# A change to a kernel

A Trainium2 kernel in Tile. Each change is traced through the code before it is run; then its result is given, and at the end why.

## The inputs

From the reference program:

~~~python
kernel_name = 'mk_gnn_resnorm_d1_gnn_r8_36cd62'
_drawn_inputs = setup_inputs
def setup_inputs(seed: int=0):
    np.random.seed(seed)
    _w = jnp.asarray
    def _rec_inputs():
        import jax
        import jax.numpy as jnp
        _gk = jax.random.key(seed)
        x = -0.000202 + 1 * jax.random.normal(jax.random.fold_in(_gk, 1), (12500, 128), jnp.float32)
        _s = jax.random.randint(jax.random.fold_in(_gk, 2), (100000,), 0, 12500, jnp.int32)
        _d = jax.random.randint(jax.random.fold_in(_gk, 3), (100000,), 0, 12500, jnp.int32)
        _loop = jnp.arange(12500, dtype=jnp.int32)
        src = jnp.concatenate([_s, _d, _loop])
        dst = jnp.concatenate([_d, _s, _loop])
        _o = jnp.argsort(dst, stable=True)
        src = src[_o]
        dst = dst[_o]
        edge_attr_128 = -4.21973e-05 + 0.999841 * jax.random.normal(jax.random.fold_in(_gk, 11), (212500, 128), jnp.float32)
        return (x, src, dst, edge_attr_128)
    x, src, dst, edge_attr_128 = _rec_inputs()
    def _L0_gnn_setup():
        import jax, jax.numpy as jnp
        import numpy as np
        NUM_HEADS = 8
        BN_EPS = 1e-05
        ATTN_EPS = 1e-06
        key = jax.random.key(seed)
        N, E, D = (6250, 75000, 128)
        ks = jax.random.split(key, 7)
        s = 1.0 / np.sqrt(D).astype(np.float32)
        return {'x': jax.random.normal(ks[0], (N, D), jnp.float32), 'edge_attr': jax.random.normal(ks[1], (E, D), jnp.float32), 'WQ': jax.random.normal(ks[2], (D, D), jnp.float32) * s, 'WK': jax.random.normal(ks[3], (D, D), jnp.float32) * s, 'WV': jax.random.normal(ks[4], (D, D), jnp.float32) * s, 'WE': jax.random.normal(ks[5], (D, D), jnp.float32) * s, 'bn_gamma': jnp.ones((D,), jnp.float32), 'bn_beta': jnp.zeros((D,), jnp.float32), 'edge_index': jax.random.randint(ks[6], (2, E), 0, N, dtype=jnp.int32)}
    _L0_gnn_all = _L0_gnn_setup()
    _L0_gnn_in = {k: v for k, v in _L0_gnn_all.items() if k in ('WQ', 'WK', 'WV', 'WE', 'bn_gamma', 'bn_beta')}
    del _L0_gnn_all
    return {'x': x, 'src': src, 'dst': dst, 'edge_attr_128': edge_attr_128, 'L0_gnn_WQ': _L0_gnn_in['WQ'], 'L0_gnn_WK': _L0_gnn_in['WK'], 'L0_gnn_WV': _L0_gnn_in['WV'], 'L0_gnn_WE': _L0_gnn_in['WE'], 'L0_gnn_bn_gamma': _L0_gnn_in['bn_gamma'], 'L0_gnn_bn_beta': _L0_gnn_in['bn_beta']}
def setup_inputs(seed=0):
    import zlib
    import numpy as np
    out = dict(_drawn_inputs(seed))
    spreads = {'L0_gnn_bn_gamma': (1.0, 0.2), 'L0_gnn_bn_beta': (0.0, 0.1)}
    factors = {}
    for name, (base, spread) in spreads.items():
        noise = np.random.default_rng([zlib.crc32(name.encode()), seed]).standard_normal(out[name].shape)
        drawn = base * np.exp(spread * noise) if base else spread * noise
        out[name] = jnp.asarray(drawn.astype(out[name].dtype))
    for name, factor in factors.items():
        out[name] = (out[name] * factor).astype(out[name].dtype)
    return out
~~~

## The kernel

This version passes the check below.

~~~python
from contextlib import ExitStack
import concourse.bass as bass
import concourse.tile as tile
from concourse import mybir
from concourse.bass import ds
from concourse._compat import with_exitstack
F32 = mybir.dt.float32
BF16 = mybir.dt.bfloat16
I32 = mybir.dt.int32
AF = mybir.ActivationFunctionType
OP = mybir.AluOpType
AX = mybir.AxisListType
ET = mybir.EngineType
P = 128
H = 8
DH = 16
W = P + H
G = 8
U = 4
WN = 64
CH = 512
NSLOT = 8
NX = 8
EARLY = 4
RUN = 64
ROWS = 8
FIRST_ROW = 5
ROW_LAG = 3
LAST = [3, 2]
def plan(N, T):
    n, r = divmod(T - sum(LAST), U)
    sizes = [U] * n + [r] * (r > 0) + list(LAST)
    assert n > 1 and len(sizes) % 2 == 0
    starts = [sum(sizes[:g]) for g in range(len(sizes))]
    cuts = list(range(0, N - 64, CH)) + [N - 64, N]
    due = {}
    thr = [0.0] * len(sizes)
    for j, c in enumerate(cuts[1:]):
        need = (c + (64 if c < N - CH else 24)) * T
        g = next((g for g, t in enumerate(starts) if t * N >= need), None)
        if g is not None:
            due.setdefault(g, []).append(j)
            thr[g] = float(c)
    return sizes, starts, cuts, due, thr
def row_groups(sizes):
    span = P // ROWS + ROW_LAG
    return [2 * g for g in range(max(FIRST_ROW + span, NX), sizes.count(U) // 2, P // ROWS)]
@with_exitstack
def gnn_kernel(
    ctx: ExitStack,
    tc: tile.TileContext,
    x: bass.AP,
    xT: bass.AP,
    src: bass.AP,
    rsrc: bass.AP,
    dst: bass.AP,
    dstb: bass.AP,
    eaT: bass.AP,
    wq: bass.AP,
    wk: bass.AP,
    wv: bass.AP,
    we: bass.AP,
    gamma: bass.AP,
    beta: bass.AP,
    thr: bass.AP,
    out: bass.AP,
    slow_only: bool = False,
):
    nc = tc.nc
    N, D = out.shape
    T = src.shape[1]
    NW = dstb.shape[1]
    usizes, ustarts, cuts, due, _ = plan(N, T)
    NG = NW // 2
    sizes = [usizes[2 * g] + usizes[2 * g + 1] for g in range(NG)]
    starts = [ustarts[2 * g] for g in range(NG)]
    NCH = len(cuts) - 1
    assert D == P and NW == len(usizes)
    ctx.enter_context(tc.manual_schedule())
    consts = ctx.enter_context(tc.tile_pool(name="consts", bufs=1))
    dram = ctx.enter_context(tc.tile_pool(name="dram", bufs=1, space=bass.MemoryType.DRAM))
    rows = ctx.enter_context(tc.tile_pool(name="rows", bufs=1))
    lps = ExitStack()
    wp = lps.enter_context(tc.tile_pool(name="work", bufs=2))
    psp = lps.enter_context(tc.tile_pool(name="psum", bufs=1, space=bass.MemoryType.PSUM))
    kvd = dram.tile([N, 2 * P], F32, name="kvd")
    relT = dram.tile([T, P], BF16, name="relT")
    small_ps = psp.tile([P, 4, P], F32, name="ps_m", bufs=1)
    sum_ps = psp.tile([P, 4 * P], F32, name="ps_a", bufs=1)
    iota_ps = sum_ps[:, W:W + P]
    def exp_ps(g):
        c = W + P + (g % 2) * G * H
        return sum_ps[:, c:c + G * H].rearrange("p (t h) -> p t h", h=H)
    nxg = min(NX, sum(k == G for k in sizes))
    srcs = consts.tile([P, T], I32, name="srcs")
    nc.scalar.dma_start(srcs[:, :nxg * G], src[:, :nxg * G])
    w_kv = consts.tile([P, 2 * P], F32, name="w_kv")
    nc.sync.dma_start(w_kv[:, :P], wk)
    nc.sync.dma_start(w_kv[:, P:], wv)
    hx = consts.tile([P, N + P], F32, name="hx")
    cut = RUN * U
    loaded = [0]
    def load_xT(upto):
        while loaded[0] < min(upto, N):
            c = loaded[0]
            n = min(512 if c < 1024 else 1024, N - c)
            nc.sync.dma_start(hx[:, c:c + n], xT[:, c:c + n])
            loaded[0] += n
    load_xT(1024)
    base_i = consts.tile([P, NW], I32, name="base_i")
    rel_i = consts.tile([P, T], I32, name="rel_i")
    rel = rel_i.bitcast(F32)
    w_q = consts.tile([P, P], F32, name="w_q")
    w_e = consts.tile([P, P], F32, name="w_e")
    gb = consts.tile([P, 2], F32, name="gb")
    def load_rest():
        nc.scalar.dma_start(base_i, bass.AP(tensor=dstb.tensor, offset=dstb.offset, ap=[[0, P], [1, NW]]))
        nc.scalar.dma_start(rel_i[:, :cut], dst[:, :cut])
        nc.scalar.dma_start(row_ids, rsrc)
        nc.scalar.dma_start(w_q, wq)
        nc.scalar.dma_start(w_e, we)
        nc.scalar.dma_start(srcs[:, nxg * G:cut], src[:, nxg * G:cut])
    def load_last():
        nc.scalar.dma_start(rel_i[:, cut:], dst[:, cut:])
        nc.scalar.dma_start(srcs[:, cut:], src[:, cut:])
        nc.scalar.dma_start(gb[:, 0:1], gamma)
        nc.scalar.dma_start(gb[:, 1:2], beta)
    io_i = wp.tile([P, 4, P], I32, name="xt", bufs=2)[:, 0, :]
    nc.gpsimd.iota(io_i, pattern=[[1, P]], base=0, channel_multiplier=0)
    pi_i = consts.tile([P, 1], I32, name="pi_i")
    nc.gpsimd.iota(pi_i, pattern=[[0, 1]], base=0, channel_multiplier=1)
    iota = consts.tile([P, P], F32, name="iota")
    nc.vector.tensor_copy(iota, io_i)
    nc.vector.tensor_copy(iota_ps, io_i)
    piota = consts.tile([P, 1], F32, name="piota")
    nc.vector.tensor_copy(piota, pi_i)
    ident = consts.tile([P, P], F32, name="ident")
    nc.vector.tensor_scalar(ident, iota, piota, None, op0=OP.is_equal)
    wiota = consts.tile([P, 1], F32, name="wiota")
    nc.vector.tensor_copy(wiota[:WN], piota[:WN])
    nc.vector.tensor_scalar(wiota[WN:], piota[WN:], float(-WN), None, op0=OP.add)
    cent = consts.tile([P, P], F32, name="cent")
    nc.vector.tensor_scalar(cent, ident, -1.0 / P, None, op0=OP.add)
    ones = consts.tile([P, 1], F32, name="ones")
    nc.vector.memset(ones, 1.0)
    ones_row = consts.tile([1, P], F32, name="ones_row")
    nc.vector.memset(ones_row, 1.0)
    eps = consts.tile([P, 1], F32, name="eps")
    nc.vector.memset(eps, 1e-5)
    nc.vector.memset(hx[:, N:], 0.0)
    stats = consts.tile([P, NCH, 6], F32, name="stats")
    KV, XG, SLOT, PAIR = {}, {}, {}, {}
    free = list(range(NSLOT))
    pending = list(range(nxg, NG))
    table = [False]
    steady = [False]
    def slot(i):
        return rows.tile([P, 2 * G * P], F32, name=f"slot{i}")
    def kv_view(g, t):
        SLOT[g] = t[0]
        v = t[1].rearrange("p (g d) -> p g d", d=2 * P)
        KV[g] = lambda a, b, c, n=P: (v[:, a:b, c:c + n] if g not in by_row or b < G else
                                      by_row[g][:, :, c:c + n])
    def gather(out, table, e):
        return nc.gpsimd.indirect_dma_start(out=out, out_offset=None, in_=table,
                                            in_offset=bass.IndirectOffsetOnAxis(ap=srcs[:, e:e + 1], axis=0))
    queued = []
    def pace(step):
        if queued:
            f, *a = queued.pop(0)
            tc.add_manual_dep(f(*a).ins, step.ins.name,
                              mybir.DependencyInfo(mybir.DependencyClass.Sync, mybir.DependencyReason.DATA),
                              reason="pace")
    by_row = {w // 2: None for w in row_groups(usizes)}
    fill = {}
    for k, g in enumerate(by_row):
        for i in range(P // ROWS):
            fill[g - ROW_LAG - P // ROWS + i] = (g, k, i)
    row_ids = consts.tile([P // ROWS, len(by_row) * ROWS], I32, name="row_ids")
    def parts(g, a, b):
        return [(a, b - 1), (b - 1, b)] if g in by_row and b == G else [(a, b)]
    def fetch_rows(g, k, i):
        if i == 0:
            by_row[g] = rows.tile([P, 1, 2 * P], F32, name="byrow", bufs=2)
        _, ids = nc.values_load_multi_w_load_instructions(
            row_ids[i:i + 1, k * ROWS:(k + 1) * ROWS], engines=(ET.SP,), min_val=0, max_val=N - 1,
            skip_runtime_bounds_check_because="node ids")
        for p, r in enumerate(ids, i * ROWS):
            nc.sync.dma_start(by_row[g][p:p + 1, 0, :], kvd[ds(r, 1), :])
    def load_kv():
        while free and pending and table[0]:
            g = pending.pop(0)
            i = free.pop(0)
            kv_view(g, (i, slot(i)))
            for j in range(sizes[g] - (g in by_row)):
                queued.append((gather, KV[g](j, j + 1, 0, 2 * P).rearrange("p a d -> p (a d)"), kvd,
                               starts[g] + j))
            while len(queued) > (G - 1 if steady[0] else 0):
                f, *a = queued.pop(0)
                f(*a)
    for g in range(nxg):
        if g % 2 == 0:
            PAIR[g // 2] = free.pop(0)
            t = slot(PAIR[g // 2])
        XG[g] = t[:, (g % 2) * G * P:(g % 2 + 1) * G * P].rearrange("p (g d) -> p g d", d=P)
        for j in range(G):
            queued.append((gather, XG[g][:, j, :], x, g * G + j))
    for _ in range(11):
        f, *a = queued.pop(0)
        f(*a)
    turn = [0]
    def evac(o, i, act=None):
        turn[0] += 1
        if act or (act is None and turn[0] % 2):
            return nc.scalar.activation(o, i, AF.Copy)
        return nc.vector.tensor_copy(o, i)
    def wide():
        t = psp.tile([P, 4, P], F32, name=("ps_e", "ps_q")[turn[0] % 2], bufs=2)
        return t.rearrange("p (a b) d -> p a (b d)", b=2)
    def turned():
        return psp.tile([P, 4, P], F32, name="ps_t", bufs=2)
    XT = {}
    def turn_x(g, a, act=None):
        XT[g, a] = wp.tile([P, 4, P], F32, name="xt", bufs=2)
        ps = turned()
        for j in range(4):
            nc.tensor.transpose(ps[:, j, :], XG[g][:, a + j, :], ident)
        evac(XT[g, a], ps, act)
    def project(g, a, ps_kv, act=None):
        for c in (0, 2):
            ps = ps_kv()
            for j in (0, 1):
                nc.tensor.matmul(ps[:, j, :], XT[g, a][:, c + j, :], w_kv, start=True, stop=True)
            evac(KV[g](a + c, a + c + 2, 0, 2 * P), ps, act)
        if a and (g % 2 or g == nxg - 1):
            free.append(PAIR[g // 2])
            load_kv()
    def within(f, g):
        if 0 <= g < NG:
            f(g)
    runs = []
    for w, k in enumerate(usizes):
        if runs and runs[-1][2] == k and runs[-1][1] - runs[-1][0] < RUN:
            runs[-1][1] = w + 1
        else:
            runs.append([w, w + 1, k])
    def vw(a, r):
        return a[:, ustarts[r[0]]:ustarts[r[0]] + (r[1] - r[0]) * r[2]].rearrange("p (g k) -> p g k", k=r[2])
    def bc(a, r):
        return a[:, r[0]:r[1], None].to_broadcast([P, r[1] - r[0], r[2]])
    base_f = consts.tile([P, NW], F32, name="base_f")
    lim = consts.tile([P, NW], F32, name="lim")
    keep = consts.tile([P, NG], F32, name="keep")
    carry = consts.tile([P, NG], F32, name="carry")
    def locate():
        nc.vector.tensor_copy(base_f, base_i)
        nc.vector.tensor_sub(lim[:, :NW - 1], base_f[:, 1:], base_f[:, :NW - 1])
        nc.vector.memset(lim[:, NW - 1:], float(P))
        of = lim.rearrange("p (g h) -> p g h", h=2)
        for h in (0, 1):
            r = slice(h * WN, (h + 1) * WN)
            nc.vector.tensor_scalar(keep[r], of[r, :, h], wiota[r], None, op0=OP.is_gt)
            nc.vector.tensor_scalar(carry[r], of[r, :, h], wiota[r], None, op0=OP.is_equal)
        nc.vector.tensor_scalar(lim, lim, WN - 0.5, None, op0=OP.min)
    def place(r):
        nc.vector.tensor_copy(vw(rel, r), vw(rel_i, r))
        nc.vector.tensor_tensor(vw(rel, r), vw(rel, r), bc(base_f, r), op=OP.subtract)
        end = ustarts[r[0]] + (r[1] - r[0]) * r[2]
        for t in range(ustarts[r[0]], end, P):
            n = min(P, end - t)
            ps = small_ps[:, 3, :]
            nc.tensor.transpose(ps[:n], rel[:, t:t + n], ident)
            row = wp.tile([P, P], BF16, name="relrow", bufs=2)
            nc.vector.tensor_copy(row[:n], ps[:n])
            nc.scalar.dma_start(relT[t:t + n, :], row[:n])
    RB = {}
    def load_rel(g):
        RB[g] = wp.tile([P, U * P], BF16, name="rb", bufs=3)
        for h in (0, 1):
            t, n = ustarts[2 * g + h], usizes[2 * g + h]
            nc.sync.dma_start(RB[g][h * WN:(h + 1) * WN, :n * P],
                              bass.AP(tensor=relT.tensor, offset=relT.offset + t * P, ap=[[0, WN], [1, n * P]]))
    mv = consts.tile([P, 2], F32, name="mv")
    ab = consts.tile([P, 2], F32, name="ab")
    def norm_factors():
        nc.vector.bn_aggr(mv, stats)
        nc.scalar.activation(ab[:, 0:1], mv[:, 1:2], AF.Sqrt, bias=eps)
        nc.vector.reciprocal(ab[:, 0:1], ab[:, 0:1])
        nc.vector.tensor_mul(ab[:, 0:1], ab[:, 0:1], gb[:, 0:1])
        nc.vector.tensor_mul(ab[:, 1:2], ab[:, 0:1], mv[:, 0:1])
        nc.vector.tensor_sub(ab[:, 1:2], gb[:, 1:2], ab[:, 1:2])
    warm = consts.tile([P, 1], F32, name="warm")
    bad = consts.tile([P, len(runs) + 1], F32, name="bad")
    bad_i = consts.tile([1, 1], I32, name="bad_i")
    def check(i):
        if i < len(runs):
            tmp = wp.tile([P, 4, P], F32, name="xt", bufs=2).rearrange("p a b -> p (a b)")[:, :RUN * U] \
                .rearrange("p (g k) -> p g k", k=U)
            r = runs[i]
            v = tmp[:, :r[1] - r[0], :r[2]]
            nc.vector.tensor_tensor(v, vw(rel, r), bc(lim, r), op=OP.is_gt)
            nc.vector.scalar_tensor_tensor(v, vw(rel, r), 0.0, v, op0=OP.is_lt, op1=OP.add,
                                           accum_out=bad[:, i:i + 1])
        elif i == len(runs):
            t, thr_s = (wp.tile([P, 4, P], F32, name="xt", bufs=2).rearrange("p a b -> p (a b)")[0:1, :NW]
                        for _ in range(2))
            assert NW <= 4 * P
            nc.sync.dma_start(thr_s, thr)
            nc.vector.memset(bad[:, i:], 0.0)
            nc.vector.tensor_tensor(t, base_f[0:1, :], thr_s, op=OP.is_lt)
            nc.vector.tensor_reduce(bad[0:1, i:], t, axis=AX.X, op=OP.add)
        elif i == len(runs) + 1:
            t = wp.tile([P, 1], F32, name="bad1", bufs=1)
            nc.vector.tensor_reduce(t, bad, axis=AX.X, op=OP.add)
            if slow_only:
                nc.vector.memset(t, 1.0)
            ps = small_ps[:, 3, :]
            nc.tensor.matmul(ps[0:1, 0:1], t, ones, start=True, stop=True)
            nc.vector.tensor_copy(bad_i, ps[0:1, 0:1])
    B4 = 4 * P
    NY = -(-N // B4)
    XR = {}
    todo = list(range(NY))
    def width(i):
        return min(B4, N - i * B4)
    def load_x():
        t = slot(free.pop(0))
        for k in range(4):
            if todo:
                i = todo.pop(0)
                XR[i] = t[:, k * B4:(k + 1) * B4]
                nc.sync.dma_start(XR[i][:, :width(i)], xT[:, i * B4:i * B4 + width(i)])
    EA, OH, OT, Q3, XW, BASE, MSG, QE, OS, AT, AGG, WT, PW = ({} for _ in range(13))
    def nt(g):
        return sizes[g]
    def halves(g):
        return [(0, usizes[2 * g]), (usizes[2 * g], nt(g))]
    def load(g):
        n = nt(g)
        EA[g] = wp.tile([P, G, P], F32, name="ea", bufs=3)
        nc.sync.dma_start(EA[g][:, :n, :].rearrange("p a b -> p (a b)"),
                          eaT[:, starts[g] * P:(starts[g] + n) * P])
    def project_main(g):
        half = [rows.tile([P, 4, 2 * P], F32, name="t", bufs=4) for _ in range(2)]
        KV[g] = lambda a, b, c, n=P: half[a // 4][:, a % 4:a % 4 + b - a, c:c + n]
        turn_x(g, 0, True)
        turn_x(g, 4, True)
        yield
        for a in (0, 4):
            project(g, a, lambda: turned().rearrange("p (a b) d -> p a (b d)", b=2), True)
            yield
    def q_window(g):
        _, BASE[g] = nc.values_load_multi_w_load_instructions(
            base_i[0:1, 2 * g:2 * g + 2], engines=(ET.Activation,), min_val=0, max_val=N,
            skip_runtime_bounds_check_because="node ids")
        XW[g] = wp.tile([P, P], F32, name="xw", bufs=7)
        for h in (0, 1):
            nc.scalar.activation(XW[g][:, h * WN:(h + 1) * WN], hx[:, ds(BASE[g][h], WN)], AF.Copy)
    def onehot(g):
        n, m = usizes[2 * g], usizes[2 * g + 1]
        t = wp.tile([P, U * P + U * WN], F32, name="oh", bufs=2)
        one = t[:, :n * P].rearrange("p (a b) -> p a b", b=P)
        two = t[:, U * P:U * P + m * WN].rearrange("p (a b) -> p a b", b=WN)
        OH[g] = [one[:, j, :] for j in range(n)] + [two[:, j, :] for j in range(m)]
        r = rel[:, starts[g]:starts[g] + nt(g)]
        nc.vector.tensor_tensor(one, iota_ps[:, None, :].to_broadcast([P, n, P]),
                                r[:, :n, None].to_broadcast([P, n, P]), op=OP.is_equal)
        nc.vector.tensor_scalar(one[:, :, WN], r[:, :n], lim[:, 2 * g:2 * g + 1], None, op0=OP.is_equal)
        pace(nc.vector.tensor_tensor(two, iota_ps[:, None, :WN].to_broadcast([P, m, WN]),
                                     r[:, n:, None].to_broadcast([P, m, WN]), op=OP.is_equal))
    def turned_onehot(g):
        OT[g] = wp.tile([P, U * P], BF16, name="ot", bufs=2)
        if usizes[2 * g] == usizes[2 * g + 1] == U:
            nc.vector.tensor_scalar(OT[g], RB[g], wiota, None, op0=OP.is_equal)
        else:
            for h in (0, 1):
                r, m = slice(h * WN, (h + 1) * WN), usizes[2 * g + h] * P
                nc.vector.tensor_scalar(OT[g][r, :m], RB[g][r, :m], wiota[r], None, op0=OP.is_equal)
    PQ, QR = {}, {}
    def q_mm(g):
        PQ[g] = small_ps[:, g % 2, :]
        nc.tensor.matmul(PQ[g], XW[g], w_q, start=True, stop=True)
    def q_hi(g):
        Q3[g] = wp.tile([P, 3, P], BF16, name="q3", bufs=2)
        nc.scalar.activation(Q3[g][:, 0, :], PQ[g], AF.Copy, scale=0.25)
    def q_mid(g):
        QR[g] = wp.tile([P, P], F32, name="qr", bufs=1)
        nc.vector.scalar_tensor_tensor(QR[g], PQ[g], 0.25, Q3[g][:, 0, :], op0=OP.mult, op1=OP.subtract)
        nc.scalar.activation(Q3[g][:, 1, :], QR[g], AF.Copy)
    def q_lo(g):
        nc.vector.tensor_sub(Q3[g][:, 2, :], QR[g], Q3[g][:, 1, :])
    def ehqe(g):
        QE[g], WT[g] = [], []
        for h, (a, b) in enumerate(halves(g)):
            eh = psp.tile([P, U * P], F32, name="ps_e", bufs=2)[:, :(b - a) * P]
            qe = psp.tile([P, U * P], F32, name="ps_q", bufs=2)[:, :(b - a) * P]
            nc.tensor.matmul(eh, w_e, EA[g][:, a:b, :].rearrange("p a b -> p (a b)"), start=True, stop=True)
            r = slice(h * WN, (h + 1) * WN)
            for k in range(3):
                nc.tensor.matmul(qe, Q3[g][r, k, :], OT[g][r, :(b - a) * P], start=(k == 0), stop=(k == 2))
            QE[g].append(qe)
            t = wp.tile([P, U * P], F32, name="wt", bufs=2)
            nc.scalar.activation(t[:, :(b - a) * P], eh, AF.Copy)
            WT[g].append(t)
    def both(g, h):
        a, b = halves(g)[h]
        t = WT[g][h][:, :(b - a) * P]
        pace(nc.vector.tensor_tensor(t, t, QE[g][h], op=OP.mult))
    def turn_back(g):
        PW[g] = []
        for h, (a, b) in enumerate(halves(g)):
            ps = turned()
            for j in range(b - a):
                nc.tensor.transpose(ps[:, j, :], WT[g][h][:, j * P:(j + 1) * P], ident)
            PW[g].append(ps)
    PR, SS, RZ = {}, {}, {}
    def products(g):
        PR[g] = wp.tile([P, G, P], F32, name="p", bufs=1)
        for i, (a, b) in enumerate(halves(g)):
            for c, d in parts(g, a, b):
                step = nc.vector.tensor_tensor(PR[g][:, c:d, :], KV[g](c, d, 0), PW[g][i][:, c - a:d - a, :],
                                               op=OP.mult)
            pace(step)
    def scores(g):
        n = nt(g)
        SS[g] = wp.tile([P, G, H], F32, name="s", bufs=1)
        pace(nc.vector.tensor_reduce(SS[g][:, :n, :], PR[g][:, :n, :].rearrange("p t (h d) -> p t h d", d=DH),
                                     axis=AX.X, op=OP.add))
    def clip_exp(g):
        n = nt(g)
        nc.vector.tensor_scalar(SS[g][:, :n, :], SS[g][:, :n, :], 5.0, -5.0, op0=OP.min, op1=OP.max)
        MSG[g] = wp.tile([P, G, W], F32, name="msg", bufs=2)
        nc.scalar.activation(exp_ps(g)[:, :n, :], SS[g][:, :n, :], AF.Exp)
        nc.scalar.activation(MSG[g][:, :n, P:], SS[g][:, :n, :], AF.Exp)
    def message(g):
        for a, b in (halves(g) if g < nxg and g not in SLOT else parts(g, 0, sizes[g])):
            nc.vector.tensor_tensor(
                MSG[g][:, a:b, :P].rearrange("p t (h d) -> p t h d", d=DH),
                KV[g](a, b, P).rearrange("p t (h d) -> p t h d", d=DH),
                exp_ps(g)[:, a:b, :, None].to_broadcast([P, b - a, H, DH]), op=OP.mult)
        if g in SLOT:
            free.append(SLOT[g])
            load_kv()
    def gather_sum(g):
        AGG[g] = sum_ps[:, :W]
        n = usizes[2 * g]
        for j in [*range(n - 1), *range(n, nt(g)), n - 1]:
            if g and j == n - 1:
                nc.tensor.matmul(AGG[g][0:1, :], carry[WN:, g - 1:g], OS[g - 1][WN:], start=False, stop=False)
            nc.tensor.matmul(AGG[g][WN if j >= n else 0:], OH[g][j], MSG[g][:, j, :], start=(j == 0),
                             stop=(j == n - 1))
    def sums_out(g):
        OS[g] = wp.tile([P, W], F32, name="os", bufs=2)
        nc.scalar.activation(OS[g], AGG[g], AF.Copy)
    def denom(g):
        RZ[g] = wp.tile([P, H], F32, name="rz", bufs=2)
        nc.vector.tensor_scalar(RZ[g], OS[g][:, P:], 1e-6, None, op0=OP.add)
    def recip(g):
        nc.vector.reciprocal(RZ[g], RZ[g])
    def attn(g):
        AT[g] = wp.tile([P, P], F32, name="at", bufs=1)
        pace(nc.vector.scalar_tensor_tensor(
            AT[g].rearrange("p (h d) -> p h d", d=DH), OS[g][:, :P].rearrange("p (h d) -> p h d", d=DH),
            keep[:, g:g + 1], RZ[g][:, :, None].to_broadcast([P, H, DH]), op0=OP.mult, op1=OP.mult))
    def add_x(g):
        ps = small_ps[:, 2, :]
        nc.tensor.matmul(ps, AT[g], ident, start=True, stop=False)
        nc.tensor.matmul(ps, ident, XW[g], start=False, stop=True)
        for h in (0, 1):
            nc.scalar.activation(hx[:, ds(BASE[g][h], WN)], ps[:, h * WN:(h + 1) * WN], AF.Copy)
    def bn_part(j):
        nc.vector.bn_stats(stats[:, j, :], hx[:, cuts[j]:cuts[j + 1]])
    NB = -(-N // P)
    def table_rows(b):
        t = rows.tile([P, 4, 2 * P], F32, name="t", bufs=4)
        for q in range(b, min(b + 4, NB), 2):
            ps = wide()
            m = min(2, NB - q)
            for i in range(m):
                n = min(P, N - (q + i) * P)
                nc.tensor.matmul(ps[:n, i, :], hx[:, (q + i) * P:(q + i) * P + n], w_kv, start=True, stop=True)
            fl = min(m, N // P - q)
            if fl:
                step = evac(t[:, q - b:q - b + fl, :], ps[:, :fl, :])
            if fl < m:
                nc.vector.tensor_copy(t[:n, q - b + fl, :], ps[:n, fl, :])
        full = min(4, N // P - b)
        if full > 0:
            nc.sync.dma_start(kvd[b * P:(b + full) * P, :].rearrange("(c p) d -> p c d", p=P), t[:, :full, :])
        if b + 4 > N // P and N % P:
            r0 = N // P * P
            nc.sync.dma_start(kvd[r0:N, :], t[:N - r0, N // P - b, :])
        while len(queued) > max(0, nxg * G - 11 - 11 * (b // 4 + 1) // 5):
            pace(step)
    NQ = -(-NB // 4)
    early = min(EARLY, nxg)
    piece = {}
    for k in range(2 * early):
        piece.setdefault(3 + k * (NQ - 4) // (2 * early), []).append((k // 2, 4 * (k % 2)))
    def both_halves(g):
        both(g, 0)
        both(g, 1)
    steps = [[(locate,)], [(place, runs[0])], [(q_window, 0), (q_window, 1)], [(q_mm, 0), (q_hi, 0)],
             [(q_mid, 0), (load_rel, 0)], [(q_lo, 0), (load, 0)], [(q_mm, 1), (q_hi, 1), (load_rel, 1)],
             [(q_mid, 1), (q_window, 2)], [(q_lo, 1), (load_rel, 2)], [(load, 1)], [(turned_onehot, 0)],
             [(turned_onehot, 1)], [], [(ehqe, 0), (both_halves, 0)], [(turn_back, 0), (q_mm, 2), (q_hi, 2)],
             [(q_mid, 2)]]
    first_step = NQ - len(steps) - 1
    assert first_step > 3 and max(piece) < first_step + 14
    for q in range(NQ):
        load_xT((q + 5) * 4 * P)
        if q == 2:
            load_rest()
        for g, a in piece.get(q, []):
            if a == 0:
                i = free.pop(0)
                kv_view(g, (i, slot(i)))
            turn_x(g, a)
        table_rows(4 * q)
        for g, a in piece.get(q, []):
            project(g, a, wide)
        k = q - first_step
        if 0 <= k < len(steps):
            for f, *a in steps[k]:
                f(*a)
    while queued:
        f, *a = queued.pop(0)
        f(*a)
    table[0] = True
    load_kv()
    ehqe(1)
    within(load, 2)
    turned_onehot(2)
    load_rel(3)
    q_window(3)
    load_rel(4)
    load(3)
    done = set()
    first_check, every = NG // 8, max(1, NG // (2 * len(runs) + 4))
    assert first_check + every * (len(runs) + 1) < NG
    steady[0] = True
    def update(g):
        denom(g)
        recip(g)
        attn(g)
        add_x(g)
    for g in range(NG):
        within(load, g + 4)
        within(load_rel, g + 5)
        if g in fill:
            fetch_rows(*fill[g])
        within(products, g)
        within(both_halves, g + 1)
        within(gather_sum, g - 1)
        within(q_mm, g + 3)
        within(scores, g)
        within(clip_exp, g)
        within(sums_out, g - 1)
        within(q_hi, g + 3)
        within(q_lo, g + 2)
        within(denom, g - 2)
        within(recip, g - 2)
        within(attn, g - 2)
        if g + 1 < nxg and g + 1 not in SLOT:
            for _ in project_main(g + 1):
                pass
        within(turn_back, g + 1)
        within(add_x, g - 2)
        within(q_window, g + 4)
        within(turned_onehot, g + 3)
        within(onehot, g)
        within(ehqe, g + 2)
        if g == NG - 1:
            update(g - 1)
            nc.scalar.activation(warm, eps, AF.Sqrt)
        within(message, g)
        within(q_mid, g + 3)
        if g == 2:
            load_last()
        for r in runs[1:]:
            if g == max(4, r[0] // 2 - 12):
                place(r)
        if g >= first_check and (g - first_check) % every == 0:
            check((g - first_check) // every)
        while free and todo and not pending:
            load_x()
        if g == NG - 2:
            flag = [nc.values_load(bad_i[0:1, 0:1], min_val=0, max_val=1 << 20,
                                   skip_runtime_bounds_check_because="a count")]
        for w in (2 * g - 3, 2 * g - 2) + (2 * g - 1, 2 * g) * (g == NG - 1):
            for j in due.get(w, []):
                bn_part(j)
                done.add(j)
    gather_sum(NG - 1)
    sums_out(NG - 1)
    update(NG - 1)
    for j in range(NCH):
        if j not in done:
            bn_part(j)
    norm_factors()
    lps.close()
    pairs = [[i] for i in range(min(2, NY))] + [list(range(i, min(i + 2, NY))) for i in range(2, NY - 1, 2)]
    if pairs[-1][-1] < NY - 1:
        pairs.append([NY - 1])
    if len(pairs[-1]) > 1 and width(NY - 1) < B4:
        pairs[-1:] = [[NY - 2], [NY - 1]]
    on_vector = {i for i in range(2, NY, 2) if width(i) == B4}
    by_reduce = {i for i in range(3, NY, 2) if width(i) == B4 and i % 6 != 1}
    def blocks(i):
        n = width(i)
        return [(k, min(P, n - k * P)) for k in range(-(-n // P))]
    def last_stage(fin, fps):
        Y, PY, V = {}, {}, {}
        row_ps = fps.tile([P, 4, P], F32, name="ps_y", bufs=8)[0:1, 0, :]
        nc.tensor.matmul(row_ps, ab[:, 1:2], cent, start=True, stop=True)
        row = fin.tile([1, P], F32, name="row", bufs=1)
        def residual(i):
            c, n = i * B4, width(i)
            Y[i] = fin.tile([P, B4], F32, name="y", bufs=6)
            y, h = Y[i][:, :n], hx[:, c:c + n]
            if i == 0:
                for a in range(0, n, 2 * P):
                    b = min(n, a + 2 * P)
                    nc.scalar.activation(y[:, a:b], h[:, a:b], AF.Identity, scale=ab[:, 0:1], bias=ab[:, 1:2])
                    nc.vector.tensor_tensor(y[:, a:b], y[:, a:b], XR[i][:, a:b], op=OP.add)
                nc.vector.tensor_copy(row, row_ps)
            elif i in on_vector:
                nc.vector.scalar_tensor_tensor(y, h, ab[:, 0:1], XR[i][:, :n], op0=OP.mult, op1=OP.add)
            else:
                nc.gpsimd.tensor_scalar(y, h, ab[:, 0:1], ab[:, 1:2], op0=OP.mult, op1=OP.add)
                nc.gpsimd.tensor_tensor(y, y, XR[i][:, :n], op=OP.add)
        def centred(i):
            PY[i] = fps.tile([P, 4, P], F32, name="ps_y", bufs=8)
            whole = i in on_vector
            if whole:
                nc.tensor.matmul(PY[i], ones_row, row[:, None, :].to_broadcast([1, 4, P]), start=True, stop=False)
            for k, m in blocks(i):
                nc.tensor.matmul(PY[i][:m, k, :], Y[i][:, k * P:k * P + m], cent, start=not whole,
                                 stop=(k == 3 or not whole))
        def spread(p):
            nb = len(blocks(p[-1]))
            return V[p[0]][:, :len(p), :nb, 0]
        def variance(p):
            v = fin.tile([P, 2, 4, 1], F32, name="v", bufs=4)
            V[p[0]] = v
            if blocks(p[-1])[-1][1] < P:
                nc.vector.memset(v, 1.0)
            for h, i in sorted(enumerate(p), key=lambda e: e[1] not in by_reduce):
                if i in by_reduce:
                    sq4 = fin.tile([P, 4, P], F32, name="sq4", bufs=2)
                    nc.scalar.activation(sq4, PY[i], AF.Square, scale=P ** -0.5)
                    nc.vector.tensor_reduce(v[:, h, :, 0], sq4, axis=AX.X, op=OP.add)
                else:
                    sq = fin.tile([P, P], F32, name="sq")
                    for k, m in blocks(i):
                        nc.scalar.activation(sq[:m], PY[i][:m, k, :], AF.Square, scale=P ** -0.5,
                                             accum_out=v[:m, h, k, :])
            nc.scalar.activation(spread(p), spread(p), AF.Sqrt, bias=eps)
        def scaled(p):
            v = V[p[0]]
            nc.vector.reciprocal(spread(p), spread(p))
            o = fin.tile([P, 2, 4, P], F32, name="o")
            for h, i in enumerate(p):
                bl = blocks(i)
                c, fb = i * B4, sum(m == P for _, m in bl)
                if fb:
                    nc.vector.tensor_tensor(o[:, h, :fb, :], PY[i][:, :fb, :],
                                            v[:, h, :fb, :].to_broadcast([P, fb, P]), op=OP.mult)
                    nc.sync.dma_start(out[c:c + fb * P, :].rearrange("(c p) d -> p c d", p=P), o[:, h, :fb, :])
                for k, m in bl[fb:]:
                    nc.vector.tensor_scalar(o[:m, h, k, :], PY[i][:m, k, :], v[:m, h, k, :], None, op0=OP.mult)
                    nc.sync.dma_start(out[c + k * P:c + k * P + m, :], o[:m, h, k, :])
        for i in range(len(pairs) + 4):
            for f, k in ((residual, i), (centred, i - 1), (variance, i - 1), (scaled, i - 2)):
                if 0 <= k < len(pairs):
                    if f in (residual, centred):
                        for c in pairs[k]:
                            f(c)
                    else:
                        f(pairs[k])
    def finish():
        with tc.tile_pool(name="fin", bufs=3) as fin, \
                tc.tile_pool(name="fps", bufs=8, space=bass.MemoryType.PSUM) as fps:
            last_stage(fin, fps)
    finish()
    with tc.If(flag[0] != 0):
        any_order(tc, N, T, hx, xT, src, dst, eaT, w_q, w_e, kvd, dram, ident, stats, cuts)
        norm_factors()
        finish()
def any_order(tc, N, T, hx, xT, src, dst, eaT, w_q, w_e, kvd, dram, ident, stats, cuts):
    nc = tc.nc
    NB = -(-N // P)
    qd = dram.tile([NB * P + P, P], F32, name="qd")
    acc = dram.tile([NB * P + P, W], F32, name="acc")
    with tc.tile_pool(name="ao", bufs=1) as ap, \
            tc.tile_pool(name="ao_ps", bufs=1, space=bass.MemoryType.PSUM) as pp:
        nc.sync.dma_start(hx[:, :N], xT)
        zero = ap.tile([P, W], F32, name="zero")
        nc.vector.memset(zero, 0.0)
        for b in range(NB + 1):
            nc.sync.dma_start(acc[b * P:(b + 1) * P, :], zero)
            qs = ap.tile([P, P], F32, name="qs", bufs=2)
            if b < NB:
                n = min(P, N + P - b * P)
                ps = pp.tile([P, P], F32, name="ps_q", bufs=2)
                nc.tensor.matmul(ps[:n], hx[:, b * P:b * P + n], w_q, start=True, stop=True)
                nc.vector.tensor_copy(qs[:n], ps[:n])
            else:
                nc.vector.memset(qs, 0.0)
            nc.sync.dma_start(qd[b * P:(b + 1) * P, :], qs)
        si = ap.tile([P, 1], I32, name="si")
        di = ap.tile([P, 1], I32, name="di")
        df = ap.tile([P, 1], F32, name="df")
        ea = ap.tile([P, P], F32, name="ea1")
        kv = ap.tile([P, 2 * P], F32, name="kv1")
        qe = ap.tile([P, P], F32, name="qe1")
        ac = ap.tile([P, W], F32, name="ac1")
        sel = ap.tile([P, P], F32, name="sel")
        s = ap.tile([P, H], F32, name="s1")
        msg = ap.tile([P, W], F32, name="msg1")
        with tc.For_i(0, T) as t:
            nc.sync.dma_start(si, src[:, ds(t, 1)])
            nc.sync.dma_start(di, dst[:, ds(t, 1)])
            nc.sync.dma_start(ea, eaT[:, ds(t * P, P)])
            nc.gpsimd.indirect_dma_start(out=kv, out_offset=None, in_=kvd,
                                         in_offset=bass.IndirectOffsetOnAxis(ap=si[:, :1], axis=0))
            nc.gpsimd.indirect_dma_start(out=qe, out_offset=None, in_=qd,
                                         in_offset=bass.IndirectOffsetOnAxis(ap=di[:, :1], axis=0))
            nc.gpsimd.indirect_dma_start(out=ac, out_offset=None, in_=acc,
                                         in_offset=bass.IndirectOffsetOnAxis(ap=di[:, :1], axis=0))
            nc.vector.tensor_copy(df, di)
            dt = pp.tile([P, P], F32, name="ps_d")
            nc.tensor.transpose(dt, df.to_broadcast([P, P]), ident)
            nc.vector.tensor_scalar(sel, dt, df, None, op0=OP.is_equal)
            eh = pp.tile([P, P], F32, name="ps_e1")
            nc.tensor.matmul(eh, ea, w_e, start=True, stop=True)
            nc.vector.scalar_tensor_tensor(qe, qe, 0.25, kv[:, :P], op0=OP.mult, op1=OP.mult)
            nc.vector.tensor_tensor(qe, qe, eh, op=OP.mult)
            nc.vector.tensor_reduce(s, qe.rearrange("p (h d) -> p h d", d=DH), axis=AX.X, op=OP.add)
            nc.vector.tensor_scalar(s, s, 5.0, -5.0, op0=OP.min, op1=OP.max)
            nc.scalar.activation(msg[:, P:], s, AF.Exp)
            nc.vector.tensor_tensor(
                msg[:, :P].rearrange("p (h d) -> p h d", d=DH), kv[:, P:].rearrange("p (h d) -> p h d", d=DH),
                msg[:, P:, None].to_broadcast([P, H, DH]), op=OP.mult)
            sm = pp.tile([P, W], F32, name="ps_s")
            nc.tensor.matmul(sm, sel, msg, start=True, stop=True)
            nc.vector.tensor_add(ac, ac, sm)
            nc.gpsimd.indirect_dma_start(out=acc, out_offset=bass.IndirectOffsetOnAxis(ap=di[:, :1], axis=0),
                                         in_=ac, in_offset=None)
        for b in range(NB):
            n = min(P, N - b * P)
            a = ap.tile([P, W], F32, name="a", bufs=2)
            nc.sync.dma_start(a, acc[b * P:(b + 1) * P, :])
            r = ap.tile([P, H], F32, name="r", bufs=2)
            nc.vector.tensor_scalar(r, a[:, P:], 1e-6, None, op0=OP.add)
            nc.vector.reciprocal(r, r)
            at = ap.tile([P, P], F32, name="at1", bufs=2)
            nc.vector.tensor_tensor(
                at.rearrange("p (h d) -> p h d", d=DH), a[:, :P].rearrange("p (h d) -> p h d", d=DH),
                r[:, :, None].to_broadcast([P, H, DH]), op=OP.mult)
            ps = pp.tile([P, P], F32, name="ps_q", bufs=2)
            nc.tensor.transpose(ps, at, ident)
            nc.vector.tensor_add(hx[:, b * P:b * P + n], hx[:, b * P:b * P + n], ps[:, :n])
        for j in range(len(cuts) - 1):
            nc.vector.bn_stats(stats[:, j, :], hx[:, cuts[j]:cuts[j + 1]])
def lay_out(x, src, dst, edge_attr_128, L0_gnn_WQ, L0_gnn_WK, L0_gnn_WV, L0_gnn_WE, L0_gnn_bn_gamma,
            L0_gnn_bn_beta):
    import numpy as np
    x, src, dst, ea = (np.asarray(a) for a in (x, src, dst, edge_attr_128))
    N, E = x.shape[0], src.shape[0]
    T = -(-E // P)
    sizes, starts, _, _, thr = plan(N, T)
    def tiles(a, fill):
        p = np.full((T * P,), fill, np.int32)
        p[:E] = a
        return np.ascontiguousarray(p.reshape(T, P).T)
    sp = tiles(src, 0)
    rsrc = [sp[:, starts[g] + G - 1].reshape(P // ROWS, ROWS) for g in row_groups(sizes)]
    eaT = np.zeros((P, T * P), np.float32)
    eaT[:, :E] = ea.T
    return {
        "x": np.ascontiguousarray(x),
        "xT": np.ascontiguousarray(x.T),
        "src": sp,
        "rsrc": np.ascontiguousarray(np.concatenate(rsrc, axis=1)),
        "dst": tiles(dst, N),
        "dstb": np.ascontiguousarray(dst[None, [t * P for t in starts]]),
        "eaT": eaT,
        "wq": np.asarray(L0_gnn_WQ), "wk": np.asarray(L0_gnn_WK),
        "wv": np.asarray(L0_gnn_WV), "we": np.asarray(L0_gnn_WE),
        "gamma": np.asarray(L0_gnn_bn_gamma).reshape(P, 1),
        "beta": np.asarray(L0_gnn_bn_beta).reshape(P, 1),
        "thr": np.asarray([thr], np.float32),
    }
def kernel(**inputs):
    import numpy as np
    import concourse.bacc as bacc
    from concourse.bass_utils import run_bass_kernel_spmd
    N = np.asarray(inputs["x"]).shape[0]
    arrays = lay_out(**inputs)
    nc = bacc.Bacc("TRN2", target_bir_lowering=False, num_devices=1)
    args = [nc.dram_tensor(k, a.shape, mybir.dt.from_np(a.dtype), kind="ExternalInput").ap()
            for k, a in arrays.items()]
    args.append(nc.dram_tensor("out", (N, P), F32, kind="ExternalOutput").ap())
    with tile.TileContext(nc) as tc:
        gnn_kernel(tc, *args)
    r = run_bass_kernel_spmd(nc, [arrays], core_ids=[0])
    return r.results[0]["out"]
~~~

## The check

Each version is built for the chip and then run in the instruction-level simulator with its race detector on. The run must end, and the outputs must be finite and agree with the reference within bounds. A version can fail by a data race, a semaphore race, a deadlock, NaN or inf, wrong values, a read of memory that it has not written, or a refusal by the build. The simulator fills memory that was never written with NaN and refuses most reads of bytes that still belong to an earlier tile. Tile gives a tile its slot at its first write; tiles of one tag take their slots in the order in which the code first writes them, while other ready work may be reordered; a deadlock over slots is found when the kernel is built. The race detector takes semaphore waits and drains, with what follows from them, as order. Queue order serves between TensorE's matmuls and transposes, except in the row-tile case below; on another engine it does not order a compute instruction's write after an earlier compute instruction's read, whatever the distance. It also counts as data races, when nothing orders them, two engines on one PSUM bank and 32-partition quadrant, reads included; two matmuls from different row tiles of one tiling mode into one bank and quadrant; and two Pool instructions in which different Q7 cores both read or both write the same 16 partitions, the cores being counted from each operand's start partition. A wait on an engine's compute instruction covers its earlier compute instructions. Most reads of SBUF or PSUM bytes last written under another tensor's name are refused, padding included.

## Change 1, to the kernel above

~~~diff
--- before.py
+++ after.py
@@ -87,10 +87,10 @@
     relT = dram.tile([T, P], BF16, name="relT")
     small_ps = psp.tile([P, 4, P], F32, name="ps_m", bufs=1)
     sum_ps = psp.tile([P, 4 * P], F32, name="ps_a", bufs=1)
-    iota_ps = sum_ps[:, W:W + P]
+    iota_ps, spare_ps = small_ps[:, 2, :], sum_ps[:, W:W + P]
     def exp_ps(g):
-        c = W + P + (g % 2) * G * H
-        return sum_ps[:, c:c + G * H].rearrange("p (t h) -> p t h", h=H)
+        c = (g % 2) * G * H
+        return small_ps[:, 3, c:c + G * H].rearrange("p (t h) -> p t h", h=H)
     nxg = min(NX, sum(k == G for k in sizes))
     srcs = consts.tile([P, T], I32, name="srcs")
     nc.scalar.dma_start(srcs[:, :nxg * G], src[:, :nxg * G])
@@ -129,13 +129,11 @@
     nc.gpsimd.iota(io_i, pattern=[[1, P]], base=0, channel_multiplier=0)
     pi_i = consts.tile([P, 1], I32, name="pi_i")
     nc.gpsimd.iota(pi_i, pattern=[[0, 1]], base=0, channel_multiplier=1)
-    iota = consts.tile([P, P], F32, name="iota")
-    nc.vector.tensor_copy(iota, io_i)
     nc.vector.tensor_copy(iota_ps, io_i)
     piota = consts.tile([P, 1], F32, name="piota")
     nc.vector.tensor_copy(piota, pi_i)
     ident = consts.tile([P, P], F32, name="ident")
-    nc.vector.tensor_scalar(ident, iota, piota, None, op0=OP.is_equal)
+    nc.vector.tensor_scalar(ident, iota_ps, piota, None, op0=OP.is_equal)
     wiota = consts.tile([P, 1], F32, name="wiota")
     nc.vector.tensor_copy(wiota[:WN], piota[:WN])
     nc.vector.tensor_scalar(wiota[WN:], piota[WN:], float(-WN), None, op0=OP.add)
@@ -268,7 +266,7 @@
         end = ustarts[r[0]] + (r[1] - r[0]) * r[2]
         for t in range(ustarts[r[0]], end, P):
             n = min(P, end - t)
-            ps = small_ps[:, 3, :]
+            ps = spare_ps
             nc.tensor.transpose(ps[:n], rel[:, t:t + n], ident)
             row = wp.tile([P, P], BF16, name="relrow", bufs=2)
             nc.vector.tensor_copy(row[:n], ps[:n])
@@ -314,7 +312,7 @@
             nc.vector.tensor_reduce(t, bad, axis=AX.X, op=OP.add)
             if slow_only:
                 nc.vector.memset(t, 1.0)
-            ps = small_ps[:, 3, :]
+            ps = spare_ps
             nc.tensor.matmul(ps[0:1, 0:1], t, ones, start=True, stop=True)
             nc.vector.tensor_copy(bad_i, ps[0:1, 0:1])
     B4 = 4 * P
@@ -353,7 +351,7 @@
         _, BASE[g] = nc.values_load_multi_w_load_instructions(
             base_i[0:1, 2 * g:2 * g + 2], engines=(ET.Activation,), min_val=0, max_val=N,
             skip_runtime_bounds_check_because="node ids")
-        XW[g] = wp.tile([P, P], F32, name="xw", bufs=7)
+        XW[g] = wp.tile([P, P], F32, name="xw", bufs=8)
         for h in (0, 1):
             nc.scalar.activation(XW[g][:, h * WN:(h + 1) * WN], hx[:, ds(BASE[g][h], WN)], AF.Copy)
     def onehot(g):
@@ -378,7 +376,7 @@
                 nc.vector.tensor_scalar(OT[g][r, :m], RB[g][r, :m], wiota[r], None, op0=OP.is_equal)
     PQ, QR = {}, {}
     def q_mm(g):
-        PQ[g] = small_ps[:, g % 2, :]
+        PQ[g] = small_ps[:, 0, :]
         nc.tensor.matmul(PQ[g], XW[g], w_q, start=True, stop=True)
     def q_hi(g):
         Q3[g] = wp.tile([P, 3, P], BF16, name="q3", bufs=2)
@@ -391,17 +389,17 @@
         nc.vector.tensor_sub(Q3[g][:, 2, :], QR[g], Q3[g][:, 1, :])
     def ehqe(g):
         QE[g], WT[g] = [], []
-        for h, (a, b) in enumerate(halves(g)):
+        for a, b in halves(g):
             eh = psp.tile([P, U * P], F32, name="ps_e", bufs=2)[:, :(b - a) * P]
-            qe = psp.tile([P, U * P], F32, name="ps_q", bufs=2)[:, :(b - a) * P]
             nc.tensor.matmul(eh, w_e, EA[g][:, a:b, :].rearrange("p a b -> p (a b)"), start=True, stop=True)
-            r = slice(h * WN, (h + 1) * WN)
-            for k in range(3):
-                nc.tensor.matmul(qe, Q3[g][r, k, :], OT[g][r, :(b - a) * P], start=(k == 0), stop=(k == 2))
-            QE[g].append(qe)
             t = wp.tile([P, U * P], F32, name="wt", bufs=2)
             nc.scalar.activation(t[:, :(b - a) * P], eh, AF.Copy)
             WT[g].append(t)
+            QE[g].append(psp.tile([P, U * P], F32, name="ps_q", bufs=2)[:, :(b - a) * P])
+        for k in range(3):
+            for h, (a, b) in enumerate(halves(g)):
+                r = slice(h * WN, (h + 1) * WN)
+                nc.tensor.matmul(QE[g][h], Q3[g][r, k, :], OT[g][r, :(b - a) * P], start=(k == 0), stop=(k == 2))
     def both(g, h):
         a, b = halves(g)[h]
         t = WT[g][h][:, :(b - a) * P]
@@ -463,9 +461,11 @@
             AT[g].rearrange("p (h d) -> p h d", d=DH), OS[g][:, :P].rearrange("p (h d) -> p h d", d=DH),
             keep[:, g:g + 1], RZ[g][:, :, None].to_broadcast([P, H, DH]), op0=OP.mult, op1=OP.mult))
     def add_x(g):
-        ps = small_ps[:, 2, :]
+        ps = small_ps[:, 1, :]
         nc.tensor.matmul(ps, AT[g], ident, start=True, stop=False)
         nc.tensor.matmul(ps, ident, XW[g], start=False, stop=True)
+    def x_out(g):
+        ps = small_ps[:, 1, :]
         for h in (0, 1):
             nc.scalar.activation(hx[:, ds(BASE[g][h], WN)], ps[:, h * WN:(h + 1) * WN], AF.Copy)
     def bn_part(j):
@@ -529,6 +529,7 @@
     table[0] = True
     load_kv()
     ehqe(1)
+    onehot(0)
     within(load, 2)
     turned_onehot(2)
     load_rel(3)
@@ -544,6 +545,7 @@
         recip(g)
         attn(g)
         add_x(g)
+        x_out(g)
     for g in range(NG):
         within(load, g + 4)
         within(load_rel, g + 5)
@@ -551,30 +553,33 @@
             fetch_rows(*fill[g])
         within(products, g)
         within(both_halves, g + 1)
+        within(add_x, g - 3)
+        within(q_mm, g + 3)
         within(gather_sum, g - 1)
-        within(q_mm, g + 3)
+        if g + 1 < nxg and g + 1 not in SLOT:
+            for _ in project_main(g + 1):
+                pass
+        within(turn_back, g + 1)
         within(scores, g)
         within(clip_exp, g)
+        within(q_hi, g + 3)
+        within(x_out, g - 3)
         within(sums_out, g - 1)
-        within(q_hi, g + 3)
         within(q_lo, g + 2)
         within(denom, g - 2)
         within(recip, g - 2)
         within(attn, g - 2)
-        if g + 1 < nxg and g + 1 not in SLOT:
-            for _ in project_main(g + 1):
-                pass
-        within(turn_back, g + 1)
-        within(add_x, g - 2)
         within(q_window, g + 4)
         within(turned_onehot, g + 3)
-        within(onehot, g)
         within(ehqe, g + 2)
+        within(q_mid, g + 3)
+        within(onehot, g + 1)
         if g == NG - 1:
+            add_x(g - 2)
+            x_out(g - 2)
             update(g - 1)
             nc.scalar.activation(warm, eps, AF.Sqrt)
         within(message, g)
-        within(q_mid, g + 3)
         if g == 2:
             load_last()
         for r in runs[1:]:
@@ -587,7 +592,7 @@
         if g == NG - 2:
             flag = [nc.values_load(bad_i[0:1, 0:1], min_val=0, max_val=1 << 20,
                                    skip_runtime_bounds_check_because="a count")]
-        for w in (2 * g - 3, 2 * g - 2) + (2 * g - 1, 2 * g) * (g == NG - 1):
+        for w in range(2 * g - 5, 2 * g + 1 if g == NG - 1 else 2 * g - 3):
             for j in due.get(w, []):
                 bn_part(j)
                 done.add(j)
~~~

### Trace

1. Hunks in order.
 - `iota_ps` moves to `small_ps[:, 2, :]`. `spare_ps` takes `sum_ps[:, 136:264]`. `exp_ps` moves to `small_ps[:, 3, c:c+64]`, with c 0 or 64.
 - The SBUF `iota` goes, and `ident` reads `iota_ps`.
 - `place` and the last `check` write `spare_ps`.
 - `xw` goes from 7 to 8 bufs.
 - `PQ` is always column block 0.
 - `ehqe` interleaves its two halves over k.
 - `add_x` uses block 1, and its copy-out becomes `x_out`.
 - `onehot(0)` precedes the loop, with `onehot(g + 1)` inside.
 - `add_x` and `x_out` run for g-3. `q_mm`, `project_main`, `turn_back`, `q_hi` and `q_mid` move.
 - The `bn_part` window range shifts by two.

2. Layout of `small_ps`, one 2 KiB bank: block 0 q, block 1 add_x, block 2 iota, block 3 exp. `exp_ps` ends at 64+64=128. Does anything still write block 2? The old `add_x` did, and now uses block 1; `place` and `check` left block 3. So iota keeps its data. `q_mm` with start=True clears the bank's written-bits only; the Trainium skill's PSUM page says data in the zero region stays.

3. Could a cleared bit break an accumulation? In `small_ps` the only multi-matmul group is `add_x`: start=True, then start=False, issued back to back on TensorE. `q_mm(g+3)` follows both. In `sum_ps`, `gather_sum` is emitted as one unbroken run, and in the main loop the transposes into `spare_ps` come at the end of an iteration, after `sums_out(g - 1)` is issued. Neither group is split.

4. Bank conflicts: `small_ps` is now touched by TensorE (q_mm, add_x), ScalarE (exp, q_hi, x_out) and VectorE (q_mid, onehot, message). Each is an access to one tile in one bank, and Tile serialises same-bank pairs of different engines within a tensor. No critical section wraps them. More waiting results, not a race.

5. `ident`: `nc.vector.tensor_scalar(ident, iota_ps, piota, ...)` has one PSUM tensor input and an SBUF scalar, which is legal. `iota_ps` is written on an earlier VectorE line. No other use of `iota` remains. In `onehot`, iota is in PSUM and `r` in SBUF; in `message`, exp is in PSUM and KV in SBUF. One PSUM input each.

6. `PQ` without alternation. Prologue: q_mm 0, q_hi 0, q_mid 0, then q_mm 1, q_hi 1, q_mid 1, then q_mm 2, q_hi 2, q_mid 2. Loop at g=0: q_mm(3), q_hi(3), q_mid(3), with q_mm(4) in the next trip. Each readout precedes the next write in code, so the tracked write-after-read covers it. `QR` has one buffer: `q_lo(g + 2)` still precedes `q_mid(g + 3)`. `Q3` has two: `q_hi(3)` at g=0 takes Q3[1]'s slot, last read by `ehqe(1)` before the loop.

7. `ehqe`: the halves write different `ps_q` tiles, hence different banks, from row tiles 0 and 64. Is a bank shared across row tiles? Two live tiles never share one. In the main loop a slot's earlier user was read by `both` before release, and that read waits for the earlier matmuls. Each bank sees k=0 start, then 1, 2. `wt` for g+2 reuses WT[g+1], whose last reader `turn_back(g + 1)` is earlier in the trip.

8. `oh` has 2 bufs. Before the loop OH[0]; g=0 adds OH[1]; g=1 runs `gather_sum(0)` and then `onehot(2)` takes OH[0]'s slot. At g=100, `gather_sum(99)` precedes `onehot(101)`. At g=207 `within` drops 208. No cycle. Is `rel` ready one trip sooner? T=1661, sizes are 414 fours, then 3 and 2; NG=208. Run 64 is placed at g=20, needed at g=31; runs 414 and 415 at g=195, needed at g=206.

9. `xw`: at trip g, `add_x(g - 3)` reads XW[g-3] before `q_window(g + 4)` allocates. Live then: g-2..g+4, seven, plus the slot being released. Eight suffice. `AT` has one buffer: `add_x(g-3)` precedes `attn(g-2)`. On the last trip attn(205), add_x(204), `add_x(205)` must be ordered: add_x(204) early, attn(205), add_x(205), x_out(205), then update(206); after the loop update(207). Every group is emitted once. `OS` has two: `sums_out(g-1)` takes OS[g-3], last read in trip g-1.

10. Does delaying `x_out` corrupt `hx`? `q_window(g+4)` reads columns from its base up. Earlier windows write those columns either not at all or as XW with `keep`=0, the original x. Writes remain in ascending g, so a later window's final value is not overwritten by an earlier one. Reading before or after an earlier window's write yields the same x.

11. `bn_part`: at trip g, groups through g-3, windows through 2g-5, are written. A due window w needs windows through w-1, so w up to 2g-4 is allowed: `range(2g-5, 2g-3)` gives 2g-5 and 2g-4. On the last trip g=207, windows through 413 are written and w runs 409..414; trip 206 ended at 408. No gap, no early statistic.

12. `project_main(g+1)` and `turn_back(g+1)` before `scores(g)`: the two `ps_t` buffers of PW[g] are consumed by `products(g)` earlier. The `t` tiles have 4 bufs: KV[g] holds two until `message(g)`; KV[g+1] takes those of KV[g-1], read in the previous trip. No wait on later code.

13. Paced gathers: `onehot(0)` meets an empty queue, since `load_kv` drained it with `steady` false. Group 16 is queued at g=8's `message`, eight trips before use; up to 7 leftovers go out through later paces or the next load. The dropped or reordered pace cannot leave a gather behind its reader.

14. `exp_ps(g)` alternates halves; `message(g)` reads in the same trip. SBUF: 512 bytes out for `iota`, 512 in for `xw`. PSUM remains 1+1+2+2+2=8 banks. BASE values on the Activation engine live one group longer, seven pairs at most; the register capacity is not in the printed lines.

15. Weighing: the riskiest new access is the permanent iota in a bank that TensorE keeps clearing bits in. It closes through `ps = small_ps[:, 1, :]`, `spare_ps` and the bits-only clear. The shifted `bn_part` range matches the delayed `x_out`. No fault was found; the remaining risk is register supply and unseen builder behaviour. The forecast is a pass.

Verdict before the run: it passes the check (chance of passing: 87 in 100).

### Result

The version passed the check.

## Why change 1 passed

A near version deadlocked:

~~~text
DeadlockException: Deadlock detected!
Tile ps_t_1291 (needed by I-1292, InstMatmult from kernel.py::225) is waiting for a slot of tag 'ps_t' (without tag= or offset=, a tile's tag is its name) of pool 'psum' (bufs=2); all of that tag's slots are held by ps_t_1213, ps_t_1218.
Tile ea_1462 (needed by I-1463, InstDMACopy from kernel.py::339) is waiting for a slot of tag 'ea' (without tag= or offset=, a tile's tag is its name) of pool 'work' (bufs=3); all of that tag's slots are held by ea_1070, ea_1179, ea_1320.
If the tiles on a line above must be live at the same time, raise bufs= for their tag or give some of them another tag.
  line 810, in kernel: with tile.TileContext(nc) as tc:
~~~

From that version to this one:

~~~diff
--- before.py
+++ after.py
@@ -557,4 +557,7 @@
         within(q_mm, g + 3)
         within(gather_sum, g - 1)
+        if g + 1 < nxg and g + 1 not in SLOT:
+            for _ in project_main(g + 1):
+                pass
         within(turn_back, g + 1)
         within(scores, g)
@@ -578,7 +581,4 @@
             nc.scalar.activation(warm, eps, AF.Sqrt)
         within(message, g)
-        if g + 1 < nxg and g + 1 not in SLOT:
-            for _ in project_main(g + 1):
-                pass
         if g == 2:
             load_last()
~~~

The tight place is tag `ps_t`, which has `bufs=2`. `turn_back(g + 1)` takes two of these tiles and keeps them in `PW[g + 1]` until `products(g + 1)` in the next trip. `project_main(g + 1)` takes its own through `turned()`: two in `turn_x` and four in `project`, six in all, each emptied by `evac`.

In this version `products(g)` has read `PW[g]`. Then `for _ in project_main(g + 1):` cycles its six tiles through both slots, and `within(turn_back, g + 1)` takes them last.

The near version ran `project_main` after `message`. It is first called at g=3, for group 4: groups 0 to 3 are in `SLOT`, and `nxg` is 8. There `turn_back(4)` already held both slots. Their release needs `products(4)`, which reads `KV[4]`, which that same `project_main(4)` must write.

The message fits: `ps_t_1291` waits while `ps_t_1213, ps_t_1218` hold the tag. These are likely the first `turn_x` tile and the two halves of `PW[4]`; the message does not name the groups. The `ea_1462` line is likely downstream, since the later `ehqe` that would release a slot is stuck behind it.

The rule comes from the code's `bufs=2` and the message. The kernel before the change also ran `project_main` first.

The trace in hindsight. The forecast was right. Step 12 decided it, since it has `PW[g]` read by `products(g)` before `project_main(g+1)` runs. It left the sharper half unsaid: `project_main` must also precede `turn_back(g + 1)`, whose two tiles outlive the trip. Step 15 ranked the iota block as riskiest, while the near run broke on `ps_t`. Step 14 left register supply open because the capacity is not printed; the pass settles it for the build and the simulator. Step 4 rested on Tile's same-bank serialising, and no race was reported. Whether the kernel behaves the same on a chip was not run.

To carry over. When calls that share a small tile tag are reordered, check which call holds its tiles into the next trip, and whether the reader that frees them needs a result that a call placed after it, but needing the same tag, must still produce.
